# Two-layer graph convolution with layer norm and a residual input

A Trainium2 kernel in Tile, and a series of changes to it. Each change is traced through the code, then its result is given.

The kernel prepares node statistics, edge indices and a first table, then `usual_path` runs two layers over groups of edge chunks. Per group, GpSimd gathers source rows, `choose` builds one-hot tiles on VectorE, and `sums` reduces the rows on TensorE into `agg`. `place` turns the sums of a finished 128-node block into `aT`, and `dense` multiplies `aT` and the block's own transposed rows `hT` with the weights before `finish`. In layer 0 the first `RAW = 76` chunks are gathered unscaled, and `look_up` scales them in place on ScalarE. Tiles come from small pools by tag, and Tile's dependences and slot releases order the engines.

## The inputs

The reference program's inputs, by name, type and shape:

~~~text
x: float32 [6250, 512]
src: int32 [100000]
dst: int32 [100000]
L0_gnn_W1_0: float32 [512, 512]
L0_gnn_W1_1: float32 [512, 512]
L0_gnn_b1: float32 [512]
L0_gnn_gamma: float32 [512]
L0_gnn_beta: float32 [512]
L0_gnn_W2_0: float32 [512, 512]
L0_gnn_W2_1: float32 [512, 512]
L0_gnn_b2: float32 [512]
~~~

## The kernel

This version passes the check below. Parts that the changes do not touch are left out, as marked.

~~~python
import math
from contextlib import ExitStack
from itertools import zip_longest
import concourse.bass as bass
import concourse.tile as tile
from concourse import mybir
from concourse._compat import with_exitstack
F32 = mybir.dt.float32
BF = mybir.dt.bfloat16
I32 = mybir.dt.int32
U8 = mybir.dt.uint8
AF = mybir.ActivationFunctionType
OP = mybir.AluOpType
AX = mybir.AxisListType
DVE = mybir.EngineType.DVE
PE = mybir.EngineType.PE
POOL = mybir.EngineType.Pool
SP = mybir.EngineType.SP
P = 128
EPS = 1e-5
SLOPE = 0.01
NO_NODE = 16384
LOADED = 8
Q = 32
NQ = P // Q
STEP = 3
DRIFT = 32
RE = 14
RAW = 76
PAD = 16
LATE = 3
AHEAD_OF = 27
JOIN = 12
FIRST = 4
SPREAD = 16
WIDE = 35
NARROW = 26
DROP = 8
NEAR = 18
FAR = (9, 4)
def parts(r):
    return [(lo, hi) for lo, hi in ((0, r - r % 16), (r - r % 16, r)) if lo < hi]
def ring(chunks, lent, most, full):
    slots, prev, last = list(range(lent)), [-1] * lent, {}
    size = most
    while len(slots) < 2 * chunks:
        for k in range(size):
            prev.append(last.get(k, -1))
            last[k] = len(slots)
            slots.append(k)
        layer, at = divmod(len(slots), chunks)
        size = full if chunks - at > 3 * full else max(NARROW if layer else WIDE, size - DROP)
    return slots[: 2 * chunks], prev[: 2 * chunks]
def load_turned(nc, t, w):
    D = w.shape[1]
    KD = D // P
    for lo in range(0, P, Q):
        of = bass.AP(tensor=w.tensor, offset=w.offset + (lo // Q) * P * D, ap=[[D, Q], [Q * D, KD], [1, D]])
        nc.sync.dma_start(t[lo : lo + Q], of)
# ... lines 60 to 75 left out
):
    nc = tc.nc
    N, D = x.shape
    E = src.shape[0]
    NB = -(-N // P)
    EP = 125
    EJ = E // EP
    assert EP * EJ == E and D % P == 0 and NB <= P and N < NO_NODE
    KD = D // P
    NC = -(-E // P)
    NG = -(-NC // P)
    TAIL = E % P
    NU = -(-NC // STEP)
    NS = -(-NU // NQ)
    unit = [max(0, NU - NQ * (NS - g)) for g in range(NS + 1)]
    rows = [min(P, N - i * P) for i in range(NB)]
    LAST = 18
    W = D + PAD
    const = ctx.enter_context(tc.tile_pool(name="const", bufs=1))
    dram = ctx.enter_context(tc.tile_pool(name="dram", bufs=1, space=bass.MemoryType.DRAM))
    def dup(ap, n):
        return bass.AP(tensor=ap.tensor, offset=ap.offset, ap=[[0, n], [1, ap.shape[0]]])
    tab = [dram.tile([n, w], F32, name=f"tab{i}") for i, (n, w) in enumerate(((NB * P, W), (N + 1, D)))]
    zero_row = (NB - LATE) * P
    assert N < NB * P
    ident = const.tile([P, P], F32, name="ident")
    iota_r = const.tile([P, P], F32, name="iota_r")
    ones = const.tile([P, 1], F32, name="ones")
    eps = const.tile([P, 1], F32, name="eps")
    root_eps = const.tile([P, 1], F32, name="root_eps")
    dinv = const.tile([P, NB], F32, name="dinv")
    ndinv = const.tile([P, NB], F32, name="ndinv")
    sdinv = const.tile([P, NB], F32, name="sdinv")
    root = const.tile([P, NB], F32, name="root")
    ln = const.tile([P, 2, NB], F32, name="ln")
    dlx = const.tile([P, 1 + STEP * NQ * NS + 1], F32, name="dlx")
    first = const.tile([P, NQ * NS + 1], F32, name="first")
    node_of = const.tile([P, NS], F32, name="node_of")
    minus = const.tile([P, 1], F32, name="minus")
    unsorted = const.tile([P, 2], F32, name="unsorted")
    bias1 = const.tile([P, D], F32, name="bias1")
    bias2 = const.tile([P, D], F32, name="bias2")
    gam = const.tile([P, D], F32, name="gam")
    bet = const.tile([P, D], F32, name="bet")
    sidx = const.tile([P, NC], I32, name="sidx")
    w_sb = [const.tile([P, KD, D], F32, name=f"w{i}") for i in range(2)]
    sc = const.tile([P, 2, NB], F32, name="sc")
    QUADS = RAW // 4
    pick = const.tile([P, QUADS + QUADS % 2], BF, name="pick")
    src_lo = const.tile([P, P], BF, name="src_lo")
    quads = const.tile([P, 4 * P], BF, name="quads")
    src_hi = const.tile([P, RAW], F32, name="src_hi")
    p_id = const.tile([P, 1], F32, name="p_id")
    stay = ExitStack()
    places = stay.enter_context(tc.tile_pool(name="places", bufs=1)).tile([P, RE + NB, W], F32, name="places")
    w_at = NB - 2 * KD
    R = RE + w_at
    w_late = places[:, R:, :D].rearrange("p (i k) d -> p i k d", i=2)
    lent = [t[:, k, :] for t in w_sb for k in range(KD)] + [bias1, bias2, gam, bet]
    X = len(lent)
    edges = ctx.enter_context(ExitStack())
    edges.enter_context(tc.manual_schedule(engines={SP}))
    ep = edges.enter_context(tc.tile_pool(name="edges", bufs=1))
    src_i = ep.tile([EP, EJ], I32, name="src_i")
    diff = ep.tile([P, P], F32, name="diff")
    FG = NC // P - (E % (P * P) == 0)
    chunks = [ep.tile([P, NG, P], I32, name=name) for name in ("src_c", "dst_c")]
    def load_chunks(t, ids, lo, hi):
        nc.sync.dma_start(t[:, lo:hi, :], ids[lo * P * P : hi * P * P].rearrange("(g c e) -> c g e", c=P, e=P))
    def load_end(t, ids):
        whole = E // P - FG * P
        if whole:
            nc.sync.dma_start(t[:whole, FG, :],
                              ids[FG * P * P : (E // P) * P].rearrange("(c e) -> c e", e=P))
        if TAIL:
            nc.sync.dma_start(t[whole : whole + 1, FG, :TAIL],
                              ids[E - TAIL :].rearrange("(c e) -> c e", c=1))
# ... lines 153 to 163 left out
    def load_x(i0, n):
        t = places[:, RE + i0 : RE + i0 + n, :D]
        full = sum(r == P for r in rows[i0 : i0 + n])
        if full:
            nc.sync.dma_start(t[:, :full, :],
                              x[i0 * P : (i0 + full) * P, :].rearrange("(i p) d -> p i d", p=P))
        for lo, hi in parts(rows[i0 + n - 1]) if full < n else ():
            at = (i0 + full) * P
            nc.sync.dma_start(t[lo:hi, full, :], x[at + lo : at + hi, :])
# ... lines 173 to 185 left out
    def load_rest(k):
        if k < 3:
            load_x(*groups[6 + k])
        if k == 2:
            nc.sync.dma_start(tab[1][zero_row : zero_row + 1, :], places[P - 1 : P, RE + NB - 1, :D])
        for t, w in zip(w_sb[k - 3 : k - 2], (W1_1, W1_0)[k - 3 :]) if k >= 3 else ():
            if k == 3:
                nc.sync.dma_start(t, w.rearrange("(k p) d -> p k d", p=P))
            else:
                load_turned(nc, t, w)
        if k == 4:
            for t, v in ((bias1, b1), (bias2, b2), (gam, gamma), (bet, beta)):
                nc.sync.dma_start(t, dup(v, P))
    LO = P // 2
    HI = 2 * NB
    GJ = 16
    assert EJ % (2 * GJ) == 0
    iota_g = ep.tile([P, HI, 2], BF, name="iota_g")
# ... lines 204 to 212 left out
    f = ep.tile([P, 1, P], F32, name="f")
    def turn_src(wps, to, lo, hi):
        copied = nc.vector.tensor_copy(to, chunks[0][:, lo:hi])
        for g in range(lo, hi):
            fT = wps.tile([P, P], F32, name="fT")
            nc.tensor.transpose(fT, to[:, g - lo, :], ident)
            n = min(P, NC - g * P)
            turned = nc.scalar.activation(sidx[:, g * P : g * P + n], fT[:, :n], AF.Copy)
        return copied, turned
    with tc.tile_pool(name="turn_ps", bufs=1, space=bass.MemoryType.PSUM) as wps:
# ... lines 223 to 225 left out
    def gather_raw(after=None):
        nonlocal issued
        while issued < min(raw, X + RE + NB):
# ... lines 229 to 236 left out
            if after is not None:
                tc.add_manual_dep(got.ins, after.ins.name,
# ... lines 239 to 243 left out
    def open_to(t, after=None):
        nonlocal raw
        raw = t
        gather_raw(after)
    rs_all, nb_all = ln[:, 0, :], ln[:, 1, :]
    nm_all = ep.tile([P, NB], F32, name="nm_all")
    sq_all = ep.tile([P, NB], F32, name="sq_all")
    sums = ep.tile([P, NB], F32, name="sums")
    def stats(i0, n):
        cols = slice(i0, i0 + n)
        for i in range(i0, i0 + n):
            junk = ep.tile([P, D], BF, name="junk")
            nc.scalar.activation(junk, places[:, RE + i, :D], AF.Copy, accum_out=sums[:, i : i + 1])
        nc.scalar.activation(nm_all[:, cols], sums[:, cols], AF.Copy, scale=-1.0 / D)
        for i in range(i0, i0 + n):
            junk = ep.tile([P, D], BF, name="junk")
# ... lines 260 to 262 left out
    def spread(i0, n):
        cols = slice(i0, i0 + n)
        nc.vector.reciprocal(rs_all[:, cols], rs_all[:, cols])
        nc.vector.tensor_mul(nb_all[:, cols], nm_all[:, cols], rs_all[:, cols])
# ... lines 267 to 277 left out
    def turn_rest(wps):
        turn_src(wps, chunks[0].bitcast(F32)[:, 1:], 1, NG)
    def turn_dst(wps):
        with tc.issue_after(copied.ins):
            low = ep.tile([P, P], I32, name="low")
# ... lines 283 to 289 left out
        dl_ps = wps.tile([P, NG * P], F32, name="dl_ps")
# ... lines 291 to 294 left out
        first_ps = wps.tile([P, NQ * NS + 1], F32, name="first_ps")
        nc.tensor.matmul(first_ps, last.to_broadcast([P, P]), dlx[:, 0 : STEP * NQ * NS + 1 : STEP], start=True, stop=True)
        nc.vector.tensor_copy(first, first_ps)
        row_ps = wps.tile([P, NS], F32, name="row_ps")
# ... lines 299 to 303 left out
        p_i = ep.tile([P, 1], I32, name="p_i")
        p_j = ep.tile([P, 1], F32, name="p_j")
# ... lines 306 to 310 left out
        high = ep.tile([P, RAW], I32, name="high")
# ... lines 312 to 320 left out
    both = ep.tile([P, NB, 2, 2], F32, name="both")
    with tc.tile_pool(name="deg", bufs=1) as dp, tc.tile_pool(name="onehot", bufs=2) as ohp, tc.tile_pool(
        name="deg_ps", bufs=1, space=bass.MemoryType.PSUM
    ) as dps:
        s_lo = dp.tile([EP, EJ], BF, name="s_lo")
        s_hi = dp.tile([EP, EJ], BF, name="s_hi")
        half_i = dp.tile([EP, EJ], I32, name="half_i")
        with tc.issue_after(copied.ins):
            nc.vector.tensor_single_scalar(half_i, src_i, LO - 1, op=OP.bitwise_and)
            nc.vector.tensor_copy(s_lo, half_i)
            half_i = dp.tile([EP, EJ], I32, name="half_i")
            nc.vector.tensor_single_scalar(half_i, src_i, 6, op=OP.arith_shift_right)
            nc.vector.tensor_copy(s_hi, half_i)
        both_ps = dps.tile([P, 2 * HI], F32, name="both_ps")
        iota_w = dps.tile([P, HI], F32, name="iota_w")
        nc.vector.tensor_copy(iota_w, iota_g.rearrange("p n s -> p (n s)").bitcast(F32))
        iota_c = iota_w.bitcast(BF).rearrange("p (n s) -> p n s", s=2)
        for g in range(EJ // (2 * GJ)):
            hot = []
            for s, n, name in ((s_lo, LO, "lo"), (s_hi, HI, "hi")):
                t = ohp.tile([EP, GJ, n, 2], BF, name=name)
# ... lines 342 to 360 left out
            if g in (1, 2):
                with tc.tile_pool(name="turn_ps", bufs=3 - g, space=bass.MemoryType.PSUM) as wps:
# ... lines 363 to 369 left out
    with tc.tile_pool(name="fold", bufs=1) as dp, tc.tile_pool(
        name="fold_ps", bufs=1, space=bass.MemoryType.PSUM
    ) as dps:
        deg = dps.tile([P, NB], F32, name="deg")
# ... lines 374 to 378 left out
        some = dp.tile([P, NB], F32, name="some")
# ... lines 380 to 385 left out
    for i0, n in others:
        cols = slice(i0, i0 + n)
        st = ep.tile([P, 7, 6], F32, name="st")
        mv = ep.tile([P, 7, 2], F32, name="mv")
# ... lines 390 to 402 left out
    unseen = const.tile([1, 1], I32, name="unseen")
# ... lines 404 to 408 left out
def usual_path(tc, have):
# ... lines 410 to 416 left out
    AHEAD = 2
    HELD = 3
    SOON = range(3, 6)
    EARLY = {NB - 4: NS - 13, NB - 3: NS - 11, NB - 2: NS - 9, NB - 1: NS - 7}
    ACT = mybir.EngineType.Activation
    UN = STEP * P * N / E
# ... lines 423 to 429 left out
    with ExitStack() as es:
        pool = es.enter_context(tc.tile_pool(name="main", bufs=2))
        psum = es.enter_context(tc.tile_pool(name="main_ps", bufs=2, space=bass.MemoryType.PSUM))
# ... lines 433 to 436 left out
        SHIFTED = D - D % P
        lidx = pool.tile([P, NC - SHIFTED], I32, name="lidx", bufs=1)
        eidx = pool.tile([P, AHEAD_OF], I32, name="eidx", bufs=1)
        e_src = pool.tile([P, AHEAD_OF, LATE], F32, name="e_src", bufs=1)
        END = NB - 1
        end_there = {g: pool.tile([P, rows[END]], F32, name=f"end_there{g}", bufs=1) for g in inside[END]}
        own_row, begun, loaded = {}, set(), set()
        LATER = places.shape[1] - R
        def together(name, some):
            for one in some[:-1]:
                tc.add_to_no_dep_group(name, one.ins)
            tc.declare_fence(some[-1].ins, group=name)
# ... lines 449 to 451 left out
        def slot(k):
            return slots[k]
        def zr(layer, t):
            k = layer * NC + t
            return lent[k] if k < X else places[:, slot(k), :D]
        def gather_to(layer, summed_to):
            nonlocal gathered
            t = gathered
            while t < NC and prev[layer * NC + t] < layer * NC + summed_to:
                own_scale = layer == 0 and t >= RAW
                nc.gpsimd.indirect_dma_start(
# ... lines 463 to 468 left out
        def gather_ahead(summed_to):
            nonlocal ahead
            while ahead < AHEAD_OF and prev[NC + ahead] < summed_to:
                nc.gpsimd.indirect_dma_start(
                    out=zr(1, ahead), out_offset=None, in_=tab[1][: zero_row + 1, :],
                    in_offset=bass.IndirectOffsetOnAxis(ap=eidx[:, ahead : ahead + 1], axis=0))
                ahead += 1
        def shift(lo, hi):
            at, up = (pool.tile([P, D], F32, name="xt")[:, : hi - lo] for _ in range(2))
# ... lines 478 to 486 left out
        def find(tag):
            nonlocal found
            if found == RAW:
                return
            ps = psum.tile([P, 4, P], F32, name=tag)
            k = found // 4
            nc.tensor.matmul(ps.rearrange("p j e -> p (j e)"), pick[: RAW // 4, k : k + 1].to_broadcast([RAW // 4, P]), quads[: RAW // 4, :],
                             start=True, stop=True)
            is_lo.append(pool.tile([P, D], F32, name="xt").rearrange("p (j e) -> p j e", j=4))
            nc.vector.tensor_scalar(is_lo[-1], ps, p_id, None, op0=OP.is_equal)
            found += 4
        def look_up(tag):
# ... lines 499 to 501 left out
            at_lo = psum.tile([P, 4, P], F32, name=tag)
# ... lines 503 to 505 left out
            for j in range(4):
                nc.tensor.matmul(at_lo[:, j, : 2 * NB], where[:, j, :], sc.rearrange("p k b -> p (k b)"),
                                 start=True, stop=True)
            is_hi = pool.tile([P, D], F32, name="t")[:, : 4 * NB].rearrange("p (j b) -> p j b", j=4)
            nc.vector.tensor_tensor(is_hi, src_hi[:, at : at + 4, None].to_broadcast([P, 4, NB]),
                                    iota_r[:, None, :NB].to_broadcast([P, 4, NB]), op=OP.is_equal)
            both = pool.tile([P, D], F32, name="aT")[:, : 8 * NB].rearrange("p (j k b) -> p j k b", j=4, k=2)
            nc.vector.tensor_tensor(both, at_lo[:, :, : 2 * NB].rearrange("p j (k b) -> p j k b", k=2),
                                    is_hi[:, :, None, :].to_broadcast([P, 4, 2, NB]), op=OP.mult)
            ac = pool.tile([P, 4, 2], F32, name="ac", bufs=4)
            nc.vector.tensor_reduce(ac, both, AX.X, OP.add)
            for j in range(4):
                nc.scalar.activation(zr(0, at + j), zr(0, at + j), AF.Relu, bias=ac[:, j, 1:2], scale=ac[:, j, 0:1])
# ... lines 519 to 531 left out
        def load(layer, i):
            if i not in EARLY and (layer, i) not in loaded:
                loaded.add((layer, i))
                load_h(layer, i, pool.tile([P, D], F32, name="h", bufs=HELD))
        def own(layer, i, far=False):
            pre[i] = own_h[i]
            hT = odd_hT if far and i % 2 else pool.tile([P, KD, P], F32, name="hT", bufs=1)
            behind[4] = nc.vector.transpose(hT.rearrange("p k (a i) -> p k a i", i=Q),
                                            own_h.pop(i).rearrange("p (a k d) -> p k a d", a=NQ, d=Q))
            return hT
        def load_x(i):
            own_x[i] = pool.tile([P, D], F32, name="xt")
            for lo, hi in parts(rows[i]):
                nc.sync.dma_start(own_x[i][lo:hi], x[i * P + lo : i * P + hi, :])
        def products(u_ps, hT, w, r, start, stop, some=range(KD)):
            for kc in some:
                nc.tensor.matmul(u_ps[:r], hT[:, kc, :r], w[:, kc, :], start=(start and kc == 0),
                                 stop=(stop and kc == KD - 1))
        def load_early(layer, i):
            if i > min(EARLY):
                load_h(layer, i, pool.tile([P, D], F32, name="pre", bufs=len(EARLY) - 1))
            else:
                load_h(layer, i, lent[0] if layer else pool.tile([P, D], F32, name="xt"))
            if layer == 0 and i >= NB - LATE:
                late[i] = own_h[i]
            if layer == 1:
                load_x(i)
        def own_part(layer, i, hT, name="an_ps"):
            r = rows[i]
            u_ps = psum.tile([P, D], F32, name=name)
            for kc in range(KD):
                nc.tensor.matmul(u_ps, hT[:, kc, :], (w_late[:, 1] if layer else w_sb[1])[:, kc, :],
                                 start=(kc == 0), stop=(kc == KD - 1))
            if layer == 0:
                nc.vector.tensor_add(pre[i][:r], u_ps[:r], bias1[:r])
            else:
                nc.vector.scalar_tensor_tensor(u_ps[:r], u_ps[:r], root[:r, i : i + 1], bias2[:r], op0=OP.mult, op1=OP.add)
                nc.vector.tensor_add(pre[i][:r], u_ps[:r], own_x.pop(i)[:r])
        def choose(g):
            at, n = unit[g], unit[g + 1] - unit[g]
            node = pool.tile([P, NQ, Q], F32, name="node", bufs=1)
            nc.vector.tensor_tensor(node[:, :n, :], first[:, at : at + n, None].to_broadcast([P, n, Q]),
                                    iota_r[:, None, :Q].to_broadcast([P, n, Q]), op=OP.add)
            sel = pool.tile([P, NQ, STEP, Q], F32, name="sel", bufs=3)
            chunk = [range(STEP * (at + q), min(STEP * (at + q + 1), NC)) for q in range(n)]
            same = sum(len(c) == STEP for c in chunk)
            for q, k in ((0, same), (same, n - same)):
                assert k < 2 or len(chunk[q]) == len(chunk[q + k - 1])
                if k > 0:
                    w = len(chunk[q])
                    of = dlx[:, 1 + chunk[q][0] : 2 + chunk[q][0]]
                    of = bass.AP(tensor=of.tensor, offset=of.offset, ap=[of.ap[0], [STEP, k], [1, w], [0, Q]])
                    behind[3] = nc.vector.tensor_tensor(sel[:, q : q + k, :w, :], of,
                                                                    node[:, q : q + k, None, :].to_broadcast([P, k, w, Q]), op=OP.is_equal)
            return sel, chunk
        def count_late(sel, chunk):
# ... lines 588 to 590 left out
            ps = psum.tile([P, LATE, P], F32, name="hT_ps")
            ones_of = sel.bitcast(BF).rearrange("p q s (e w) -> p q s e w", w=2)
            for q in some:
                t, n = chunk[q][0], len(chunk[q])
                for bs in (range(2), range(2, LATE)):
                    w = len(bs)
                    hot = pool.tile([P, D], F32, name="t").bitcast(BF)[:, : n * w * P].rearrange(
# ... lines 598 to 604 left out
            cnt = pool.tile([P, D], F32, name="aT")[:, : LATE * P].rearrange("p (b e) -> p b e", b=LATE)
# ... lines 606 to 622 left out
        def sums(layer, g, sel, chunk, cnt=None, some=None, opens=True, closes=True):
            n = len(chunk)
            if opens:
                summed[0] = psum.tile([P, D], F32, name="ps")
# ... lines 627 to 642 left out
            if closes:
                together(f"sums{layer}_{g}", members)
                wide = 3 * layer <= g < NS - NEAR and g % 2
                agg[g] = pool.tile([P, D], F32, name="pre" if wide else "agg", bufs=3)
# ... lines 647 to 649 left out
        def spots(i, some, far=False):
            r = rows[i]
            assert len(some) <= 3
            there = [odd_there[:, k, :] if far and i % 2 else pool.tile([P, P], F32, name="there", bufs=3)
                     for k in range(len(some))]
            for t, g in zip(there, some):
                m = Q * (unit[g + 1] - unit[g])
                behind[1] = nc.vector.tensor_scalar(t[:m, :r], iota_r[:m, :r], node_of[:m, g : g + 1],
                                                    -(1.0 + i * P), op0=OP.subtract, op1=OP.is_equal)
            return there
        def place(layer, i, some):
            r = rows[i]
            ps = psum.tile([P, KD, P], F32, name="hT_ps")
            there = theres.pop(i) if i in theres else spots(i, some)
            all_of = []
            for kc in range(KD):
                for t, g in zip(there, some):
                    m = Q * (unit[g + 1] - unit[g])
                    all_of.append(nc.tensor.matmul(ps[:, kc, :r], agg[g][:m, kc * P : (kc + 1) * P], t[:m, :r],
                                                   start=(g == some[0]), stop=(g == some[-1])))
            together(f"place{layer}_{i}", all_of)
            aT = pool.tile([P, KD, P], F32, name="aT")
            behind[2] = nc.vector.tensor_copy(aT[:, :, :r], ps[:, :, :r])
            return aT
        def end_matrices():
            r = rows[END]
            at = pool.tile([P, D], F32, name="xt")[:, :r]
            nc.vector.tensor_scalar_add(at, iota_r[:, :r], 1.0 + END * P)
            ps = psum.tile([P, D], F32, name="u_ps")[:, :r]
            nc.tensor.matmul(ps, ones.to_broadcast([P, P]), own_row.pop(0)[:, :r], start=True, stop=True)
            for g, t in end_there.items():
                m = Q * (unit[g + 1] - unit[g])
                nc.vector.scalar_tensor_tensor(t[:m], at[:m], node_of[:m, g : g + 1], ps[:m], op0=OP.is_equal,
                                               op1=OP.mult)
        def place_end(some):
            r = rows[END]
            if END not in placed:
                placed[END] = psum.tile([P, KD, P], F32, name="an_ps")
# ... lines 688 to 693 left out
        def end_block(layer):
            r = rows[END]
            aT = pool.tile([P, KD, P], F32, name="hT", bufs=1)
            ps = placed.pop(END)
            for lo in range(0, KD, KD // 2):
                nc.vector.tensor_copy(aT[:, lo : lo + KD // 2, :r], ps[:, lo : lo + KD // 2, :r])
            return aT
        def end_products(aT):
            r = rows[END]
            o = pool.tile([P, D], F32, name="t")
            own = pre.pop(END)
            for lo in range(0, D, D // 2):
                cols = slice(lo, lo + D // 2)
                u_ps = psum.tile([P, D], F32, name="u_ps")[:, : D // 2]
# ... lines 708 to 715 left out
        def finish(layer, i, v):
            r = rows[i]
            v = v[:r]
            if layer == 1:
                o = pool.tile([P, D], F32, name="t")
# ... lines 721 to 726 left out
            st = pool.tile([P, 6], F32, name="st")
            mv = pool.tile([P, 2], F32, name="mv")
            nc.vector.bn_stats(st[:r], v)
            nc.vector.bn_aggr(mv[:r], st[:r])
            sd = pool.tile([P, 1], F32, name="sd")
            nc.scalar.activation(sd[:r], mv[:r, 1:2], AF.Sqrt, bias=eps[:r])
            rs = pool.tile([P, 1], F32, name="rs")
# ... lines 734 to 736 left out
            t = late[i] if i in late else pool.tile([P, D], F32, name="t")
# ... lines 738 to 742 left out
        def turn(layer, i, left=()):
            if layer == 1 and i not in EARLY:
                load_x(i)
            for k, hT, aT in left:
                dense(layer, k, hT, aT)
            for k in range(i, min(i + AHEAD + 1, NB)):
                load(layer, k)
            return place(layer, i, inside[i])
        def second(layer, i, aT, some=range(KD)):
            w1 = w_late[:, 0] if layer else w_sb[0]
            if i not in started:
                started[i] = psum.tile([P, D], F32, name="u_ps")
                begun.add(i)
            products(started[i], aT, w1, rows[i], i in begun and some[0] == 0, some[-1] == KD - 1, some)
            if some[-1] == KD - 1:
                begun.discard(i)
                finish(layer, i, started.pop(i))
        def dense(layer, i, hT, aT):
            if hT is not None:
                own_part(layer, i, hT)
            second(layer, i, aT)
        def check():
            wrong = pool.tile([1, 8], F32, name="wrong", bufs=1)
            n = 0
            def count(v, op, than):
                nonlocal n
                w = v.shape[-1]
                ok = pool.tile([P, D], F32, name="xt")[0:1, :w]
                nc.vector.tensor_single_scalar(ok, v, than, op=op)
                nc.vector.tensor_reduce(wrong[:, n : n + 1], ok, AX.X, OP.add)
                n += 1
            for at, num in ((1, min(D, NC - 1)), (1 + D, NC - 1 - D)):
                if num > 0:
                    ps = psum.tile([P, D], F32, name="u_ps")[0:1, :num]
                    nc.tensor.matmul(ps, ident[:, 0:1], dlx[:, at + 1 : at + 1 + num], start=True, stop=False)
                    nc.tensor.matmul(ps, minus, dlx[:, at : at + num], start=False, stop=True)
                    count(ps, OP.is_lt, 0.0)
                    yield
            of = pool.tile([P, D], F32, name="xt")[0:1, :]
            nc.vector.tensor_sub(of[:, :NU], first[0:1, 1 : NU + 1], first[0:1, :NU])
            count(of[:, :NU], OP.is_gt, float(Q - 1))
            m = NS - 1
            of = pool.tile([P, D], F32, name="xt")[0:1, :]
            nc.vector.scalar_tensor_tensor(of[:, :m], iota_r[0:1, :m], -NQ * UN, first[0:1, unit[1] : NU : NQ],
                                           op0=OP.mult, op1=OP.add)
            nc.vector.tensor_scalar_add(of[:, :m], of[:, :m], -mean[1])
            nc.vector.tensor_mul(of[:, :m], of[:, :m], of[:, :m])
            count(of[:, :m], OP.is_gt, float(DRIFT * DRIFT))
            count(of[:, m - 1 : m], OP.is_gt, float(drift[m] * drift[m]))
            yield
            halves = [(lo, min(lo + D, NC)) for lo in range(0, NC, D)]
            assert len(halves) == 2
            for j, (lo, hi) in enumerate(halves):
                up = pool.tile([P, D], F32, name="xt")[:, : P - 1]
                nc.vector.tensor_sub(up, ident[:, 1:], ident[:, : P - 1])
                ps = psum.tile([P, D], F32, name="u_ps")[: P - 1, : hi - lo]
                nc.tensor.matmul(ps, up, dlx[:, 1 + lo : 1 + hi], start=True, stop=True)
                ok = pool.tile([P, D], F32, name="xt")[: P - 1, : hi - lo]
                nc.vector.tensor_single_scalar(ok, ps, 0.0, op=OP.is_lt)
                nc.vector.tensor_reduce(unsorted[: P - 1, j : j + 1], ok, AX.X, OP.add)
                yield
            ps = psum.tile([P, D], F32, name="u_ps")[0:1, 0:1]
            for j in range(2):
                nc.tensor.matmul(ps, unsorted[: P - 1, j : j + 1], ones[: P - 1, 0:1], start=(j == 0), stop=(j == 1))
            nc.vector.tensor_copy(wrong[:, n : n + 1], ps)
            n += 1
            ok = pool.tile([P, D], F32, name="xt")[0:1, 0:1]
            nc.vector.tensor_reduce(ok, wrong[:, :n], AX.X, OP.add)
            nc.vector.tensor_single_scalar(unseen, ok, 0.0, op=OP.is_gt)
        checking, scaled = check(), None
        find("ps")
        find("ps")
# ... lines 815 to 817 left out
        for layer in range(2):
            if layer == 1:
                gathered = AHEAD_OF
                for i in range(AHEAD):
                    load(layer, i)
            i, chosen, left, done, far_left = 0, {}, [], set(), []
            for g in range(NS - 1):
# ... lines 825 to 833 left out
                due = []
                far = FAR[layer] <= g < NS - NEAR
                def finished():
                    at_i, rest = i, left
                    if g == NS - JOIN or inside[at_i].stop > g:
                        for k, hT, aT in rest:
                            dense(layer, k, hT, aT)
                        rest = []
                    while inside[at_i].stop <= g:
                        due.append((at_i, turn(layer, at_i, rest)))
                        rest = []
                        at_i += 1
                    return at_i, []
                soon = layer == 0 and g in SOON
                if far and left:
                    far_left, left = [[k, g - 1, aT, hT] for k, hT, aT in left], []
                if g == NS - NEAR:
                    for k, _, aT, hT in far_left:
                        if layer == 1 and k not in own_x:
                            load_x(k)
                        dense(layer, k, hT or own(layer, k), aT)
                    far_left = []
                if not (soon or far):
                    i, left = finished()
                if g == NS - 2 and layer == 0:
# ... lines 859 to 861 left out
                def scale_for(k, some):
                    with ExitStack() as order:
                        for ins in behind.values():
                            order.enter_context(tc.issue_after(ins.ins))
                        done.add(k)
                        return scale(*some)
                if layer == 0 and g not in done:
                    scaled = scale_for(g, (sel, chunk))
                with ExitStack() as order:
                    if layer == 1 and g == 0:
                        order.enter_context(tc.issue_after(behind_rows[0].ins))
                    for k in range(g + 1, g + (3 if far else 2)):
                        if layer == 0 and far and k == g + 2:
                            scaled = scale_for(g + 1, chosen[g + 1])
                        if k not in chosen:
                            chosen[k] = choose(k)
                if far:
                    k = i
                    while inside[k].stop <= g:
                        if k not in theres:
                            theres[k] = spots(k, inside[k], True)
                        k += 1
                    for one in far_left:
                        if one[1] == g - 1 and one[3] is None:
                            one[3] = own(layer, one[0], True)
                            if layer == 1:
                                load_x(one[0])
                    prepared = [behind[3], behind[1]] + ([scaled] if layer == 0 else []) + ([behind[4]] if 4 in behind else [])
                cnt = None
# ... lines 891 to 895 left out
                if g < NS - 2:
                    sums(layer, g, sel, chunk, cnt)
                    if soon:
                        i, left = finished()
                    if far:
                        with ExitStack() as order:
                            for ins in prepared:
                                order.enter_context(tc.issue_after(ins.ins))
                            for k, _, aT, hT in [one for one in far_left if one[1] <= g - 2]:
                                if layer == 1 and k not in own_x:
                                    load_x(k)
                                dense(layer, k, hT, aT)
                            far_left = [one for one in far_left if one[1] > g - 2]
                            while inside[i].stop < g:
                                far_left.append([i, g, place(layer, i, inside[i]), None])
                                i += 1
                        k = i
                        while inside[k].stop <= g:
                            load(layer, k)
                            k += 1
                else:
# ... lines 917 to 925 left out
                if layer == 0 and g == 12:
                    own_row[0] = pool.tile([P, D], F32, name="xt")
# ... lines 928 to 930 left out
                if layer == 0 and g == 1:
                    assert STEP * unit[g + 1] >= X
                    load_rest(3)
                    for k in range(AHEAD):
                        load(0, k)
                    load_rest(4)
                if layer == 0 and g == NS - 16:
                    with tc.issue_after(scaled.ins):
                        shift(0, SHIFTED)
                        shift(SHIFTED, NC)
                if layer == 0:
                    look_up("hT_ps")
                    find("hT_ps")
                if not far and g < NS - JOIN - 1 and inside[i].stop <= g + 1 and i not in theres:
                    theres[i] = spots(i, inside[i])
                for k, aT in due:
                    hT = None if k in EARLY else own(layer, k)
                    if g < NS - JOIN - 1:
                        left.append((k, hT, aT))
                    else:
                        dense(layer, k, hT, aT)
                if layer == 0:
                    look_up("hT_ps")
# ... lines 954 to 956 left out
                for k, at in EARLY.items():
                    if g == at - 2:
                        load_early(layer, k)
                    if g == at:
                        own_part(layer, k, own(layer, k), "u_ps")
                if g == NS - 2:
                    if layer == 0:
                        r = rows[NB - 1]
                        started[NB - 1] = psum.tile([P, D], F32, name="u_ps")
                        nc.tensor.matmul(started[NB - 1][:r], ident[:r, :r], pre[NB - 1][:r], start=True, stop=False)
                    if layer == 0:
                        gather_ahead(STEP * unit[g + 1])
                    assert i == NB - 2 and inside[i].stop < NS
                    aT = turn(layer, i)
                    if layer == 0:
                        with tc.issue_after(behind[1].ins), tc.issue_after(scaled.ins), tc.issue_after(behind_rows[0].ins):
                            scale(*chosen[g + 1], (0, NQ // 2))
                    last, at = chosen.pop(g + 1)
                    assert len(at) == NQ and min(len(c) for c in at) > 1
                    head = [(s, q) for s in range(STEP) for q in range(NQ // 2)][:-1]
                    one = [(STEP - 1, NQ // 2 - 1)] + [(s, NQ - 1) for s in range(len(at[NQ - 1]))]
                    two = [(s, NQ // 2) for s in range(STEP)]
                    assert NQ == 4 and len(one) <= STEP
                    tail = [k for both in zip_longest(one, two) for k in both if k]
                    sums(layer, NS - 1, last, at, None, head, True, False)
                    place_end(inside[END][:-1])
                    if layer == 0:
                        with tc.issue_after(behind[2].ins):
                            scale(last, at, (NQ // 2, NQ))
                    second(layer, i, aT, range(KD // 2) if layer else range(KD))
                    sums(layer, NS - 1, last, at, None, tail, False, True)
                    if layer == 0:
# ... lines 989 to 1001 left out
def general_path(tc, x, src, dst, bias1, bias2, gam, bet, w_sb, w_first, w_late, dinv, ndinv, ident, iota_r, eps,
# ... lines 1003 to 1005 left out
    N, D = x.shape
    E = src.shape[0]
    NB = -(-N // P)
    NC = -(-E // P)
    EP = 125
    EJ = E // EP
    KD = D // P
    NS = NC + NB - 1
    NG = -(-NS // P)
    TAIL = NC * P - E
    rows = [min(P, N - i * P) for i in range(NB)]
    const = ctx.enter_context(tc.tile_pool(name="g_const", bufs=1))
    ones = const.tile([P, P], F32, name="g_ones")
    diff = const.tile([P, P], F32, name="g_diff")
# ... lines 1020 to 1022 left out
    dram = ctx.enter_context(tc.tile_pool(name="g_dram", bufs=1, space=bass.MemoryType.DRAM))
    z_tab = [dram.tile([N, D], F32, name=f"z_tab{i}") for i in range(2)]
    e_src = dram.tile([NC, P], I32, name="e_src")
    e_dst = dram.tile([NC, P], I32, name="e_dst")
# ... lines 1027 to 1029 left out
    for k, w in enumerate(w_late):
        w_sb.append(const.tile([P, KD, D], F32, name=f"w_late{k}"))
        nc.sync.dma_start(w_sb[-1], w.rearrange("(k p) d -> p k d", p=P))
    acc = const.tile([P, NB * D], F32, name="acc")
    dl = const.tile([P, NG * P], F32, name="dl_g")
    sidx = const.tile([P, NG * P], I32, name="sidx_g")
    brow = const.tile([1, NG * P], I32, name="brow")
    nc.vector.memset(acc[:, (NB - 1) * D :], 0.0)
    edges = ExitStack()
    ep = edges.enter_context(tc.tile_pool(name="g_edges", bufs=1))
    src_i = ep.tile([EP, EJ], I32, name="src_g")
    dst_i = ep.tile([EP, EJ], I32, name="dst_g")
    half_i = ep.tile([EP, EJ], I32, name="half_g")
    nc.sync.dma_start(src_i, src.rearrange("(p j) -> p j", j=EJ))
    nc.sync.dma_start(dst_i, dst.rearrange("(p j) -> p j", j=EJ))
    next_i = ep.tile([EP, 1], I32, name="next_i")
    nc.sync.dma_start(next_i[: EP - 1], dst[EJ:].rearrange("(p j) -> p j", j=EJ)[:, 0:1])
    dst_f = ep.tile([EP, EJ + 1], F32, name="dst_f")
# ... lines 1048 to 1050 left out
    counts = ep.tile([EP, NB + 2], F32, name="counts")
    scr = ep.tile([EP, EJ], F32, name="scr")
# ... lines 1053 to 1059 left out
    off = ep.tile([P, NB + 2], F32, name="off")
    cidx = ep.tile([P, NG], I32, name="cidx")
    b_lo = ep.tile([P, NG], F32, name="b_lo")
    unsorted = ep.tile([1, 1], I32, name="unsorted")
    with tc.tile_pool(name="step_ps", bufs=1, space=bass.MemoryType.PSUM) as sps:
        off_ps = sps.tile([P, NB + 2], F32, name="off_ps")
# ... lines 1066 to 1068 left out
        at = ep.tile([P, 2, NB], F32, name="at")
        at_i = ep.tile([P, 2, NB], I32, name="at_i")
# ... lines 1071 to 1073 left out
        at_s = ep.tile([P, 2, NB], I32, name="at_s")
        nc.vector.tensor_single_scalar(at_s, at_i, 7, op=OP.arith_shift_right)
        row = ep.tile([P, 2, NB], F32, name="row")
        nc.vector.tensor_copy(row, at_s)
        full = ep.tile([P, NB], F32, name="full")
        nc.vector.tensor_tensor(full, off[:, 1 : NB + 1], off[:, :NB], op=OP.is_gt)
        n_st = ep.tile([P, NB], F32, name="n_st")
        nc.vector.tensor_sub(n_st, row[:, 1, :], row[:, 0, :])
        nc.vector.scalar_tensor_tensor(n_st, n_st, 1.0, full, op0=OP.add, op1=OP.mult)
        ends = ep.tile([P, NB], F32, name="ends0")
        nc.vector.tensor_copy(ends, n_st)
        k = 1
        while k < NB:
            more = ep.tile([P, NB], F32, name=f"ends{k}")
# ... lines 1088 to 1090 left out
        shift = ep.tile([P, NB], F32, name="shift")
        nc.vector.tensor_sub(shift, row[:, 0, :], ends)
        nc.vector.tensor_add(shift, shift, n_st)
        t_id = ep.tile([P, NG], F32, name="t_id")
        nc.gpsimd.iota(t_id, pattern=[[P, NG]], base=0, channel_multiplier=1,
                       allow_small_or_imprecise_dtypes=True)
        cmp = ep.tile([P, NG, NB], F32, name="cmp")
# ... lines 1098 to 1100 left out
        b_of = ep.tile([P, NG], F32, name="b_of")
# ... lines 1102 to 1106 left out
        c_of = ep.tile([P, NG], F32, name="c_of")
# ... lines 1108 to 1111 left out
        for g in range(NG):
            b_ps = sps.tile([1, P], F32, name="b_ps", bufs=2)
# ... lines 1114 to 1117 left out
    if TAIL:
        tail = ep.tile([1, 2, TAIL], I32, name="tail")
# ... lines 1120 to 1123 left out
    def layer_norm_stats(pool, v, r):
        st = pool.tile([P, 6], F32, name="st")
        mv = pool.tile([P, 2], F32, name="mv")
        nc.vector.bn_stats(st[:r], v)
        nc.vector.bn_aggr(mv[:r], st[:r])
        sd = pool.tile([P, 1], F32, name="sd")
        nc.scalar.activation(sd[:r], mv[:r, 1:2], AF.Sqrt, bias=eps[:r])
        rs = pool.tile([P, 1], F32, name="rs")
        nc.vector.reciprocal(rs[:r], sd[:r])
        return mv, rs
    def products(pool, psum, h, r, i, wz, wu, table, add):
        hT_ps = psum.tile([P, KD, P], F32, name="hT_ps")
        for kc in range(KD):
            nc.tensor.transpose(hT_ps[:, kc, :r], h[:r, kc * P : (kc + 1) * P], ident[:r, :r])
        hT = pool.tile([P, KD, P], F32, name="hT")
        nc.scalar.activation(hT[:, :, :r], hT_ps[:, :, :r], AF.Copy)
        z_ps = psum.tile([P, D], F32, name="z_ps")
        u_ps = psum.tile([P, D], F32, name="u_ps")
# ... lines 1142 to 1144 left out
        z = pool.tile([P, D], F32, name="z")
# ... lines 1146 to 1148 left out
    with tc.tile_pool(name="l1", bufs=2) as pool, tc.tile_pool(
        name="l1_ps", bufs=2, space=bass.MemoryType.PSUM
    ) as psum:
        for i, r in enumerate(rows):
            xt = pool.tile([P, D], F32, name="xt")
            nc.sync.dma_start(xt[:r], x[i * P : i * P + r, :])
            mv, rs = layer_norm_stats(pool, xt[:r], r)
            nb = pool.tile([P, 1], F32, name="nb")
            nc.vector.scalar_tensor_tensor(nb[:r], mv[:r, 0:1], -1.0, rs[:r], op0=OP.mult, op1=OP.mult)
            h = pool.tile([P, D], F32, name="h")
# ... lines 1159 to 1162 left out
    with tc.tile_pool(name="group", bufs=1) as gp, tc.tile_pool(
        name="group_ps", bufs=1, space=bass.MemoryType.PSUM
    ) as gps:
        with tc.If(n_off > 0):
            hi_f = gp.tile([EP, EJ], F32, name="hi_f")
            before = gp.tile([P, P], F32, name="before")
            place = gp.tile([P, NB], F32, name="place")
# ... lines 1170 to 1173 left out
            with tc.For_i(0, EJ) as j:
                oh = gp.tile([EP, NB], F32, name="oh")
                nc.vector.tensor_tensor(oh, hi_f[:, bass.ds(j, 1)].to_broadcast([EP, NB]),
                                        iota_r[:EP, :NB], op=OP.is_equal)
                rank = gps.tile([P, NB], F32, name="rank")
                total = gps.tile([P, NB], F32, name="total")
                nc.tensor.matmul(rank, before[:EP, :], oh, start=True, stop=True)
                nc.tensor.matmul(total, ones[:EP, :], oh, start=True, stop=True)
                to = gp.tile([EP, NB], F32, name="to")
                nc.vector.tensor_add(to, rank[:EP], place[:EP])
                nc.vector.tensor_mul(to, to, oh)
                pos = gp.tile([EP, 1], F32, name="pos")
                nc.vector.tensor_reduce(pos, to, AX.X, OP.add)
                pos_i = gp.tile([EP, 1], I32, name="pos_i")
                nc.vector.tensor_copy(pos_i, pos)
                nc.vector.tensor_add(place, place, total)
                for tab, vals, name in ((e_src, src_i, "vs"), (e_dst, dst_i, "vd")):
                    v = gp.tile([EP, 1], I32, name=name)
# ... lines 1192 to 1196 left out
    with tc.tile_pool(name="rows", bufs=3) as rp, tc.tile_pool(
        name="rows_ps", bufs=2, space=bass.MemoryType.PSUM
    ) as rps:
        for g in range(NG):
            cols = slice(g * P, (g + 1) * P)
            for tab, res in ((e_src, sidx), (e_dst, dl)):
                e_r = rp.tile([P, P], I32, name="e_r")
# ... lines 1204 to 1206 left out
                e_f = rp.tile([P, P], F32, name="e_f")
# ... lines 1208 to 1211 left out
                eT = rps.tile([P, P], F32, name="eT")
# ... lines 1213 to 1215 left out
    def propagate(table, tag):
        with tc.tile_pool(name=f"p{tag}", bufs=4) as pool, tc.tile_pool(
            name=f"p{tag}_ps", bufs=4, space=bass.MemoryType.PSUM
        ) as psum:
            blocks = ()
            for t in range(NS):
# ... lines 1222 to 1227 left out
                zr = pool.tile([P, D], F32, name="zr", bufs=12)
# ... lines 1229 to 1231 left out
                sel = pool.tile([P, P], F32, name="sel")
                nc.vector.tensor_scalar(sel, iota_r, dl[:, t : t + 1], None, op0=OP.is_equal)
                ps = psum.tile([P, D], F32, name="ps")
# ... lines 1235 to 1239 left out
    with tc.tile_pool(name="l2", bufs=3) as pool, tc.tile_pool(
        name="l2_ps", bufs=2, space=bass.MemoryType.PSUM
    ) as psum:
        for i, r in enumerate(rows):
            xt = pool.tile([P, D], F32, name="xt")
            nc.sync.dma_start(xt[:r], x[i * P : i * P + r, :])
            xb = pool.tile([P, D], F32, name="xb")
# ... lines 1247 to 1249 left out
            h = pool.tile([P, D], F32, name="h")
# ... lines 1251 to 1256 left out
    STORE = 8
# ... lines 1258 to 1265 left out
_INS = ['x', 'src', 'dst', 'L0_gnn_W1_0', 'L0_gnn_W1_1', 'L0_gnn_b1', 'L0_gnn_gamma', 'L0_gnn_beta',
        'L0_gnn_W2_0', 'L0_gnn_W2_1', 'L0_gnn_b2']
_OUTS = [((6250, 512), 'float32')]
def kernel(**inputs):
# ... lines 1270 to 1276 left out
    for name in _INS:
        a = _np.ascontiguousarray(inputs[name])
        arrays[f"in_{name}_dram"] = a
        args.append(nc.dram_tensor(f"in_{name}_dram", a.shape, _mybir.dt.from_np(a.dtype), kind="ExternalInput").ap())
    for i, (shape, dtype) in enumerate(_OUTS):
        dt = _mybir.dt.from_np(_np.dtype(dtype))
        args.append(nc.dram_tensor(f"out_{i}_dram", shape, dt, kind="ExternalOutput").ap())
# ... lines 1284 to 1289 left out
~~~

## The check

Each version is built for the chip and then run in the instruction-level simulator with its race detector on. The run must end, and the outputs must be finite and agree with the reference within bounds. A version can fail by a data race (a PSUM bank conflict among them), a semaphore race, a deadlock, NaN or inf, wrong values, a read of memory that it has not written, or a refusal by the build. The simulator fills memory that was never written with NaN and refuses most reads of bytes that still belong to an earlier tile. Tile gives a tile its slot at its first write; tiles of one tag take their slots in the order in which the code first writes them, while other ready work may be reordered; a deadlock over slots is found when the kernel is built.

## Change 1, to the kernel above

This one passes the check and is taken as given; some later changes start from it.

~~~diff
--- before.py
+++ after.py
@@ -37,7 +37,8 @@
 NARROW = 26
 DROP = 8
 NEAR = 18
-FAR = (9, 4)
+FAR = (0, 4)
+RAW_FAR = 9
 def parts(r):
     return [(lo, hi) for lo, hi in ((0, r - r % 16), (r - r % 16, r)) if lo < hi]
 def ring(chunks, lent, most, full):
@@ -509,9 +510,8 @@
             is_hi = pool.tile([P, D], F32, name="t")[:, : 4 * NB].rearrange("p (j b) -> p j b", j=4)
             nc.vector.tensor_tensor(is_hi, src_hi[:, at : at + 4, None].to_broadcast([P, 4, NB]),
                                     iota_r[:, None, :NB].to_broadcast([P, 4, NB]), op=OP.is_equal)
-            both = pool.tile([P, D], F32, name="aT")[:, : 8 * NB].rearrange("p (j k b) -> p j k b", j=4, k=2)
-            nc.vector.tensor_tensor(both, at_lo[:, :, : 2 * NB].rearrange("p j (k b) -> p j k b", k=2),
-                                    is_hi[:, :, None, :].to_broadcast([P, 4, 2, NB]), op=OP.mult)
+            both = at_lo[:, :, : 2 * NB].rearrange("p j (k b) -> p j k b", k=2)
+            nc.vector.tensor_tensor(both, both, is_hi[:, :, None, :].to_broadcast([P, 4, 2, NB]), op=OP.mult)
             ac = pool.tile([P, 4, 2], F32, name="ac", bufs=4)
             nc.vector.tensor_reduce(ac, both, AX.X, OP.add)
             for j in range(4):
@@ -810,6 +810,8 @@
             nc.vector.tensor_reduce(ok, wrong[:, :n], AX.X, OP.add)
             nc.vector.tensor_single_scalar(unseen, ok, 0.0, op=OP.is_gt)
         checking, scaled = check(), None
+        for k in range(AHEAD):
+            load(0, k)
         find("ps")
         find("ps")
         for k in range(2):
@@ -844,7 +846,7 @@
                         rest = []
                         at_i += 1
                     return at_i, []
-                soon = layer == 0 and g in SOON
+                soon = not far and layer == 0 and g in SOON
                 if far and left:
                     far_left, left = [[k, g - 1, aT, hT] for k, hT, aT in left], []
                 if g == NS - NEAR:
@@ -876,17 +878,18 @@
                         if k not in chosen:
                             chosen[k] = choose(k)
                 if far:
+                    ahead_of = layer == 1 or g >= RAW_FAR
                     k = i
-                    while inside[k].stop <= g:
+                    while ahead_of and inside[k].stop <= g:
                         if k not in theres:
                             theres[k] = spots(k, inside[k], True)
                         k += 1
                     for one in far_left:
-                        if one[1] == g - 1 and one[3] is None:
+                        if ahead_of and one[1] == g - 1 and one[3] is None:
                             one[3] = own(layer, one[0], True)
                             if layer == 1:
                                 load_x(one[0])
-                    prepared = [behind[3], behind[1]] + ([scaled] if layer == 0 else []) + ([behind[4]] if 4 in behind else [])
+                    prepared = [behind[k] for k in (1, 3, 4) if k in behind] + ([scaled] if layer == 0 and scaled else [])
                 cnt = None
                 if layer == 1:
                     with ExitStack() as order:
@@ -904,7 +907,7 @@
                             for k, _, aT, hT in [one for one in far_left if one[1] <= g - 2]:
                                 if layer == 1 and k not in own_x:
                                     load_x(k)
-                                dense(layer, k, hT, aT)
+                                dense(layer, k, hT or own(layer, k), aT)
                             far_left = [one for one in far_left if one[1] > g - 2]
                             while inside[i].stop < g:
                                 far_left.append([i, g, place(layer, i, inside[i]), None])
@@ -931,8 +934,6 @@
                 if layer == 0 and g == 1:
                     assert STEP * unit[g + 1] >= X
                     load_rest(3)
-                    for k in range(AHEAD):
-                        load(0, k)
                     load_rest(4)
                 if layer == 0 and g == NS - 16:
                     with tc.issue_after(scaled.ins):
~~~

## Change 2, to the kernel above

~~~diff
--- before.py
+++ after.py
@@ -810,6 +810,8 @@
             nc.vector.tensor_reduce(ok, wrong[:, :n], AX.X, OP.add)
             nc.vector.tensor_single_scalar(unseen, ok, 0.0, op=OP.is_gt)
         checking, scaled = check(), None
+        for k in range(AHEAD):
+            load(0, k)
         find("ps")
         find("ps")
         for k in range(2):
@@ -931,8 +933,6 @@
                 if layer == 0 and g == 1:
                     assert STEP * unit[g + 1] >= X
                     load_rest(3)
-                    for k in range(AHEAD):
-                        load(0, k)
                     load_rest(4)
                 if layer == 0 and g == NS - 16:
                     with tc.issue_after(scaled.ins):
~~~

The change moves the layer 0 `load` calls for the first `AHEAD` blocks from group 1, between `load_rest(3)` and `load_rest(4)`, to before the first `find` calls. Two things are to be checked: whether the rows that `load_h` reads for these blocks are already written at the earlier point, and whether the `h` slots taken there are released before later `load` calls need them.

`load(0, k)` fetches layer 0's rows for blocks 0 and 1. The lines of `load_h` are left out; layer 0's rows are taken to come from results of the preparation, which `usual_path` receives in `have`. The old and the new call both stand inside `usual_path`, so the preparation is traced before either, and Tile makes each load wait for the traced writers of what it reads. `load_rest(3)`, which the calls no longer follow, fills `w_sb[0]` from `W1_1`. The rows are ready at the earlier point.

Tag `h` has `HELD = 3` slots. At both points blocks 0 and 1 are the first two tiles of the tag, and `loaded` makes later calls for them return at once. `turn(0, 0)` loops over blocks 0 to 2, so only block 2 is new, and it takes the third slot. Block 3 is first loaded in `turn(0, 1)`, after block 0's `own` and after the `dense` taken from `left`. Its writer therefore waits only for work written before it, and the order within the tag is unchanged.

Verdict: it passes the check.

Result: the version passed the check.

## Change 3, on top of change 1

~~~diff
--- before.py
+++ after.py
@@ -846,7 +846,7 @@
                         rest = []
                         at_i += 1
                     return at_i, []
-                soon = not far and layer == 0 and g in SOON
+                soon = layer == 0 and g in SOON
                 if far and left:
                     far_left, left = [[k, g - 1, aT, hT] for k, hT, aT in left], []
                 if g == NS - NEAR:
~~~

The change drops `not far` from `soon`, so layer 0 groups in `SOON` run both `finished()` and the far block after `sums`. Two things are to be checked: whether each block reaches `place` and `dense` exactly once with its own `aT`, and whether the last reader of the single `hT` slot is issued before the next `own` writes that tag.

With `FAR = (0, 4)`, groups 3 to 5 of layer 0 are both `soon` and `far`. After `sums`, `finished()` places a closing block, and the `due` loop appends it to `left`. The next group runs `far_left, left = [[k, g - 1, aT, hT] for k, hT, aT in left], []`, which replaces the list. An entry stamped `s` reaches `dense` in group `s + 2`, by `one[1] <= g - 2`.

Take blocks that close in neighbouring groups, say 3 and 4. Group 4 stamps the first with 3 and keeps it, since 3 <= 2 is false. Its `finished()` then places the second, and the `due` loop puts it in `left`. At the top of group 5 the list is rebound to the second alone, one step before the first was due. That block never reaches `dense`, `second` or `finish`, so its rows of `tab[1]` stay unwritten and layer 1 gathers NaN. A chip would gather whatever those bytes held.

The single `hT` slot does not stall: a lost block's `hT` has no reader, so it is released after its transpose and the next `own` can write.

Verdict: it produces NaN or inf.

Result: the version produced NaN or inf.

~~~text
NonfiniteError: tab1_61 has 1024 nan elements, 1.5625% of the runs that the gather moves
~~~

## Change 4, to the kernel above

~~~diff
--- before.py
+++ after.py
@@ -509,7 +509,7 @@
             is_hi = pool.tile([P, D], F32, name="t")[:, : 4 * NB].rearrange("p (j b) -> p j b", j=4)
             nc.vector.tensor_tensor(is_hi, src_hi[:, at : at + 4, None].to_broadcast([P, 4, NB]),
                                     iota_r[:, None, :NB].to_broadcast([P, 4, NB]), op=OP.is_equal)
-            both = pool.tile([P, D], F32, name="aT")[:, : 8 * NB].rearrange("p (j k b) -> p j k b", j=4, k=2)
+            both = pool.tile([P, D], F32, name="h", bufs=HELD)[:, : 8 * NB].rearrange("p (j k b) -> p j k b", j=4, k=2)
             nc.vector.tensor_tensor(both, at_lo[:, :, : 2 * NB].rearrange("p j (k b) -> p j k b", k=2),
                                     is_hi[:, :, None, :].to_broadcast([P, 4, 2, NB]), op=OP.mult)
             ac = pool.tile([P, 4, 2], F32, name="ac", bufs=4)
~~~

The change takes the product tile `both` in `look_up` from tag `h`, with `HELD` buffers, instead of tag `aT`. Two things are to be checked: whether one of the three `h` slots is free at each first write of `both`, counting the blocks that `load` holds in `own_h` until `own`, and whether `both` is released by its `tensor_reduce` before the next `load` needs that slot.

`load(0, 0)` and `load(0, 1)` take two `h` slots in group 1, and `turn(0, 0)` adds block 2: three of `HELD = 3`. `own` does not free block 0's tile, because `pre[i] = own_h[i]` and `own_part` writes it again with `nc.vector.tensor_add(pre[i][:r], u_ps[:r], bias1[:r])`. That `dense` waits in `left` for the next group. In the group that closes block 0, `look_up` follows `turn`, and `both` is a fourth tile.

Now the circle. Without `both` there is no `ac`, and the activation on `zr(0, at + j)` does not scale its raw chunks; later `both` tiles queue behind in tag order. `sums` needs scaled rows. In `SOON` groups `dense` is written after `sums`, and the kernel's `tc.manual_schedule(engines={PE, POOL, SP})` keeps matmuls in the order written. With `sums` issued first, block 0's `hT` and `h` stay held, and `both` waits for that `h`. Two unread `at_lo` tiles also fill `hT_ps`, and two unread `is_hi` tiles fill `t`.

The `tensor_reduce` that would release `both` before block 3's `load` is never reached.

Verdict: it deadlocks.

Result: the version deadlocked.

~~~text
DeadlockException: Deadlock detected!
Tile hT_1869 (needed by I-1870, InstStreamTranspose from kernel.py::539) is waiting for a slot of tag 'hT' (without tag= or offset=, a tile's tag is its name) of pool 'main' (bufs=1); all of that tag's slots are held by hT_1709.
Tile t_1771 (needed by I-1772, InstTensorTensor from kernel.py::510) is waiting for a slot of tag 't' (without tag= or offset=, a tile's tag is its name) of pool 'main' (bufs=2); all of that tag's slots are held by t_1689, t_1716.
Tile node_2143 (needed by I-2144, InstTensorTensor from kernel.py::573) is waiting for a slot of tag 'node' (without tag= or offset=, a tile's tag is its name) of pool 'main' (bufs=1); all of that tag's slots are held by node_2063.
[cut]
~~~

## Change 5, on top of change 1

~~~diff
--- before.py
+++ after.py
@@ -510,8 +510,9 @@
             is_hi = pool.tile([P, D], F32, name="t")[:, : 4 * NB].rearrange("p (j b) -> p j b", j=4)
             nc.vector.tensor_tensor(is_hi, src_hi[:, at : at + 4, None].to_broadcast([P, 4, NB]),
                                     iota_r[:, None, :NB].to_broadcast([P, 4, NB]), op=OP.is_equal)
-            both = at_lo[:, :, : 2 * NB].rearrange("p j (k b) -> p j k b", k=2)
-            nc.vector.tensor_tensor(both, both, is_hi[:, :, None, :].to_broadcast([P, 4, 2, NB]), op=OP.mult)
+            both = pool.tile([P, D], F32, name="aT")[:, : 8 * NB].rearrange("p (j k b) -> p j k b", j=4, k=2)
+            nc.vector.tensor_tensor(both, at_lo[:, :, : 2 * NB].rearrange("p j (k b) -> p j k b", k=2),
+                                    is_hi[:, :, None, :].to_broadcast([P, 4, 2, NB]), op=OP.mult)
             ac = pool.tile([P, 4, 2], F32, name="ac", bufs=4)
             nc.vector.tensor_reduce(ac, both, AX.X, OP.add)
             for j in range(4):
~~~

The change puts the product `both` in `look_up` back into an SBUF tile of tag `aT`, while layer 0 keeps the far schedule from `g` 0. Two things are to be checked: whether `at_lo` is fully read before its `hT_ps` slot is written again, and whether an `aT` slot is free for `both` whenever `far_left` holds tiles from `place` for a later `dense`.

Four matmuls write `at_lo`, and the `tensor_tensor` into `both` is its reader. Tile holds the `hT_ps` slot until that read, so `at_lo` is not overwritten early; but the read now needs an `aT` slot for its output.

`pool` has `bufs=2`, so `aT` has two slots. In far group `g`, `dense` consumes entries with `one[1] <= g - 2`, the entry of `g - 1` stays in `far_left`, and `place` adds that of `g`. When neighbouring groups close blocks, both slots hold tiles with readers still to come, and `look_up`, written next, asks for a third.

The first slot is freed by `second` inside group `g + 1`'s `dense`, written after that group's `sums`; the kernel's `tc.manual_schedule(engines={PE, POOL, SP})` keeps matmuls in the order written, here with `sums` issued first. `sums` needs the raw rows that the activation on `zr(0, at + j)` scales with `ac`, and `ac` is reduced from the waiting `both`. So `both` waits for `dense`, `dense` for `sums`, and `sums` for `both`. With `sums` stopped, the three `sel` slots fill, and `choose` stalls on `sel` and `node`.

Verdict: it deadlocks.

Result: the version deadlocked.

~~~text
DeadlockException: Deadlock detected!
Tile node_2145 (needed by I-2146, InstTensorTensor from kernel.py::574) is waiting for a slot of tag 'node' (without tag= or offset=, a tile's tag is its name) of pool 'main' (bufs=1); all of that tag's slots are held by node_2035.
Tile sel_2037 (needed by I-2038, InstTensorTensor from kernel.py::585) is waiting for a slot of tag 'sel' (without tag= or offset=, a tile's tag is its name) of pool 'main' (bufs=3); all of that tag's slots are held by sel_1757, sel_1886, sel_1978.
Tile aT_1931 (needed by I-1932, InstTensorTensor from kernel.py::514) is waiting for a slot of tag 'aT' (without tag= or offset=, a tile's tag is its name) of pool 'main' (bufs=2); all of that tag's slots are held by aT_1793, aT_1922.
[cut]
~~~
